# A change to a kernel

A Trainium2 kernel in Tile for eight cores. Each change is traced through the code before it is run; then its result is given, and at the end why.

## The inputs

From the reference program:

~~~python
kernel_name = 'mk_seq_preln_d1_jaxref_r8_f2696e'
_drawn_inputs = setup_float32
def setup_float32(seed: int=0):
    np.random.seed(seed)
    _w = jnp.asarray
    def _L0_attn_setup():
        import jax, jax.numpy as jnp
        import numpy as np
        NUM_HEADS = 16
        HIDDEN = 128
        HEAD = HIDDEN // NUM_HEADS
        key = jax.random.key(0)
        k1, k2 = jax.random.split(key)
        embeddings = jax.random.normal(k1, (4, 256, HIDDEN), dtype=jnp.float32)
        w_qkv = jax.random.normal(k2, (HIDDEN, 3 * HIDDEN), dtype=jnp.float32) * (1.0 / np.sqrt(HIDDEN))
        return {'embeddings': embeddings, 'w_qkv': w_qkv}
    _L0_attn_in = _L0_attn_setup()
    def _L0_ffn_setup():
        import jax, jax.numpy as jnp
        import numpy as np
        EPS = 1e-09
        key = jax.random.key(0)
        k1, k2, k3, k4 = jax.random.split(key, 4)
        B, T, H, D, E = (2, 256, 128, 128, 8)
        x = jax.random.normal(k1, (B, T, H), dtype=jnp.float32)
        gate_w = jax.random.normal(k2, (E, H), dtype=jnp.float32) * 0.02
        gate_up_proj = jax.random.normal(k3, (E, H, 2 * D), dtype=jnp.float32) * 0.02
        down_proj = jax.random.normal(k4, (E, D, H), dtype=jnp.float32) * 0.02
        return {'x': x, 'gate_w': gate_w, 'gate_up_proj': gate_up_proj, 'down_proj': down_proj}
    _L0_ffn_in = _L0_ffn_setup()
    _d = {'L0_attn_embeddings': _L0_attn_in['embeddings'], 'L0_attn_w_qkv': _L0_attn_in['w_qkv'], 'L0_ffn_gate_w': _L0_ffn_in['gate_w'], 'L0_ffn_gate_up_proj': _L0_ffn_in['gate_up_proj'], 'L0_ffn_down_proj': _L0_ffn_in['down_proj']}
    _x0 = _d['L0_attn_embeddings']
    _d['L0_attn_embeddings'] = jax.random.normal(jax.random.fold_in(jax.random.key(0), 1), (16, 512, 128), dtype=_x0.dtype)
    del _x0
    return _d
def setup_float32(seed=0):
    import zlib
    import numpy as np
    out = dict(_drawn_inputs(seed))
    spreads = {}
    factors = {'L0_ffn_gate_w': 8.0, 'L0_ffn_gate_up_proj': 8.0, 'L0_ffn_down_proj': 8.0}
    for name, (base, spread) in spreads.items():
        noise = np.random.default_rng([zlib.crc32(name.encode()), seed]).standard_normal(out[name].shape)
        drawn = base * np.exp(spread * noise) if base else spread * noise
        out[name] = jnp.asarray(drawn.astype(out[name].dtype))
    for name, factor in factors.items():
        out[name] = (out[name] * factor).astype(out[name].dtype)
    return out
def setup_inputs():
    return {k: jnp.asarray(v).astype(jnp.bfloat16) for k, v in setup_float32(0).items()}
~~~

## The kernel

This version passes the check below.

~~~python
import math
import concourse.bass as bass
from concourse import mybir
from concourse.masks import make_identity
F32 = mybir.dt.float32
BF16 = mybir.dt.bfloat16
ACT = mybir.ActivationFunctionType
ALU = mybir.AluOpType
AX = mybir.AxisListType
ENG = mybir.EngineType
NCORE = 8
H = 16
D = 8
HID = 128
NE = 8
SCALE = 1.0 / math.sqrt(128.0)
GROUPS = [list(range(8))]
F2MAX = 40.0
EPS = 1e-9
BLOCKS = [(0, 0, 2), (0, 2, 2), (1, 0, 2), (1, 2, 2)]
def input_shard_spec():
    return {"L0_attn_embeddings": (("core_a", "core_b", "hbm"), None, None)}
def kernel(tc, ins, outs):
    nc = tc.nc
    x_d = ins["L0_attn_embeddings"]
    w_d = ins["L0_attn_w_qkv"]
    gw_d = ins["L0_ffn_gate_w"]
    gu_d = ins["L0_ffn_gate_up_proj"]
    dp_d = ins["L0_ffn_down_proj"]
    out_d = outs[0]
    PSUM = bass.MemoryType.PSUM
    DRAM = bass.MemoryType.DRAM
    with (
        tc.tile_pool(name="const", bufs=1) as cp,
        tc.tile_pool(name="work", bufs=2) as wp,
        tc.tile_pool(name="pt", bufs=5) as pp,
        tc.tile_pool(name="dr", bufs=2, space=DRAM) as drp,
        tc.tile_pool(name="ps_s", bufs=2, space=PSUM) as ps_s,
        tc.tile_pool(name="ps_f", bufs=2, space=PSUM) as ps_f,
        tc.tile_pool(name="ps_o", bufs=1, space=PSUM) as ps_o,
        tc.tile_pool(name="ps_m", bufs=1, space=PSUM) as ps_m,
    ):
        x_sb = cp.tile([128, 2, 4, HID], BF16, name="x_sb")
        xr = x_d.rearrange("b (p t) h -> p b t h", t=4)
        nc.sync.dma_start(out=x_sb[:, 0], in_=xr[:, 0])
        w_sb = cp.tile([128, 384], BF16, name="w_sb")
        nc.scalar.dma_start(out=w_sb[:], in_=w_d[:, :])
        nc.sync.dma_start(out=x_sb[:, 1], in_=xr[:, 1])
        gw_sb = cp.tile([NE, HID], BF16, name="gw_sb")
        nc.sync.dma_start(out=gw_sb[:], in_=gw_d[:, :])
        gu_sb = cp.tile([128, NE, 256], BF16, name="gu_sb")
        nc.sync.dma_start(out=gu_sb[:], in_=gu_d.rearrange("e h q -> h e q"))
        dp_sb = cp.tile([128, NE, HID], BF16, name="dp_sb")
        nc.sync.dma_start(out=dp_sb[:], in_=dp_d.rearrange("e q h -> q e h"))
        warm = cp.tile([128, 512], BF16, name="warm")
        epsb = cp.tile([128, 1], F32, name="epsb")
        epsq = cp.tile([128, 1], F32, name="epsq")
        thr = cp.tile([1, 1], F32, name="thr")
        nhalf = cp.tile([128, 8], F32, name="nhalf")
        vaug = cp.tile([128, 2, 4, H, 9], BF16, name="vaug")
        vsafe = cp.tile([128, 2, 4, H, 9], BF16, name="vsafe")
        idb = cp.tile([128, 128], BF16, name="idb")
        idf = cp.tile([128, 128], F32, name="idf")
        mask = cp.tile([128, H], F32, name="mask")
        bd = cp.tile([128, H, D], F32, name="bd")
        xres = cp.tile([128, 2, 4, HID], F32, name="xres")
        nc.vector.memset(warm[:], 0.0)
        nc.vector.memset(epsb[:], 1e-5)
        nc.vector.memset(thr[:], -F2MAX)
        nc.vector.memset(nhalf[:], -0.5)
        nc.vector.memset(vaug[:, :, :, :, 8:9], 1.0)
        def head_select(t, pat):
            nc.gpsimd.memset(t, 1.0)
            nc.gpsimd.affine_select(
                out=t, in_=t, compare_op=ALU.is_ge, fill=0.0, base=0,
                pattern=[[-8, H]] + pat, channel_multiplier=1,
            )
            nc.gpsimd.affine_select(
                out=t, in_=t, compare_op=ALU.is_ge, fill=0.0, base=7,
                pattern=[[8, H]] + pat, channel_multiplier=-1,
            )
        head_select(mask[:], [])
        head_select(bd[:], [[0, D]])
        make_identity(nc, idb[:])
        nc.gpsimd.tensor_copy(xres[:, 0], x_sb[:, 0])
        nc.gpsimd.tensor_copy(xres[:, 1], x_sb[:, 1])
        kT = [cp.tile([128, 512], BF16, name=f"kT{b}") for b in range(2)]
        qT = [cp.tile([128, 512], BF16, name=f"qT{b}") for b in range(2)]
        qm = [[cp.tile([128, 512], BF16, name=f"qm{b}_{h}") for h in range(H)] for b in range(2)]
        xnT = [cp.tile([128, 512], BF16, name=f"xnT{b}") for b in range(2)]
        gwT = cp.tile([128, NE], F32, name="gwT")
        def warm_pe(n):
            for _ in range(n):
                wps = ps_s.tile([128, 512], F32, name="wps", tag="s")
                nc.tensor.matmul(wps[:], warm[:, 0:128], warm[:], start=True, stop=True)
        def guard_gram():
            gp = ps_f.tile([128, 2, 128], F32, name="gp", tag="f")
            for i in range(2):
                wi = w_sb[:, i * 128 : (i + 1) * 128]
                nc.tensor.matmul(gp[:, i], wi, wi, start=True, stop=True)
            g0 = wp.tile([128, 128], F32, name="g0")
            nc.scalar.copy(g0[:], gp[:, 0])
            return gp, g0
        def guard_norms(gp, g0):
            g1 = wp.tile([128, 128], F32, name="g1")
            nc.vector.tensor_tensor(out=g1[:], in0=g0[:], in1=gp[:, 1], op=ALU.mult)
            g2 = wp.tile([128, 128], F32, name="g2")
            gr = wp.tile([128, 1], F32, name="gr")
            nc.vector.scalar_tensor_tensor(
                out=g2[:], in0=g1[:], scalar=1.0, in1=bd[:].rearrange("p h d -> p (h d)"),
                op0=ALU.mult, op1=ALU.mult, accum_out=gr[:],
            )
            fp = ps_f.tile([1, H], F32, name="fp", tag="f")
            nc.tensor.matmul(fp[:], gr[:], mask[:], start=True, stop=True)
            return fp
        def guard_flag(fp):
            scr = wp.tile([1, H], F32, name="scr")
            flag = wp.tile([1, 1], F32, name="flag")
            nc.scalar.activation(scr[:], fp[:], ACT.Relu, bias=thr[:], accum_out=flag[:])
            return flag
        def safe_attention():
            sp = wp
            xnTs = cp.tile([128, 2, 512], BF16, name="xnTs")
            kTs = cp.tile([128, 2, 512], BF16, name="kTs")
            qTs = cp.tile([128, 2, 512], BF16, name="qTs")
            att = cp.tile([128, 2, 4, HID], F32, name="att")
            nc.gpsimd.memset(vsafe[:], 1.0)
            for b in range(2):
                for t in range(4):
                    xt = x_sb[:, b, t, :]
                    junk = sp.tile([128, HID], F32, name="junk")
                    xc = sp.tile([128, HID], F32, name="xc")
                    nm = sp.tile([128, 1], F32, name="nm")
                    var = sp.tile([128, 1], F32, name="var")
                    xn = sp.tile([128, HID], BF16, name="xns")
                    nc.scalar.activation(junk[:], xt, ACT.Copy, scale=-1.0 / HID, accum_out=nm[:])
                    nc.scalar.activation(xc[:], xt, ACT.Identity, bias=nm[:])
                    nc.scalar.activation(
                        junk[:], xc[:], ACT.Square, scale=1.0 / math.sqrt(HID), accum_out=var[:]
                    )
                    nc.gpsimd.tensor_scalar(var[:], var[:], 1e-5, None, op0=ALU.add)
                    nc.gpsimd.tensor_tensor(out=var[:], in0=var[:], in1=nhalf[:, 0:1], op=ALU.pow)
                    nc.gpsimd.tensor_scalar(xn[:], xc[:], var[:, 0:1], None, op0=ALU.mult)
                    tp = ps_m.tile([128, 128], BF16, name="tps", tag="m")
                    nc.tensor.transpose(tp[:], xn[:], idb[:])
                    nc.scalar.copy(xnTs[:, b, t * 128 : (t + 1) * 128], tp[:])
                for dst, c0 in ((qTs, 0), (kTs, 128)):
                    pr = ps_f.tile([128, 512], F32, name="prs", tag="f")
                    nc.tensor.matmul(
                        pr[:], w_sb[:, c0 : c0 + 128], xnTs[:, b, :], start=True, stop=True
                    )
                    nc.scalar.copy(dst[:, b, :], pr[:])
                vp = ps_f.tile([128, 4, H, D], F32, name="vps", tag="f")
                for t in range(4):
                    nc.tensor.matmul(
                        vp[:, t], xnTs[:, b, t * 128 : (t + 1) * 128], w_sb[:, 256:384],
                        start=True, stop=True,
                    )
                nc.scalar.copy(vsafe[:, b, :, :, 0:8], vp[:])
            with tc.For_i(0, H, 1) as h:
                for b in range(2):
                    qh = sp.tile([128, 512], BF16, name="qhs")
                    mh = sp.tile([128, 1], F32, name="mhs")
                    vh = sp.tile([128, 4, 9], BF16, name="vhs")
                    oh = sp.tile([128, 4, D], F32, name="ohs")
                    nc.gpsimd.tensor_copy(mh[:], mask[:, bass.ds(h, 1)])
                    nc.gpsimd.tensor_copy(vh[:], vsafe[:, b, :, bass.ds(h, 1), :])
                    nc.gpsimd.tensor_scalar(qh[:], qTs[:, b, :], mh[:, 0:1], None, op0=ALU.mult)
                    for t in range(4):
                        s_ps = ps_f.tile([128, 512], F32, name="sps", tag="f")
                        nc.tensor.matmul(
                            s_ps[:], qh[:, t * 128 : (t + 1) * 128], kTs[:, b, :],
                            start=True, stop=True,
                        )
                        sc = sp.tile([128, 512], F32, name="scs")
                        nc.scalar.mul(sc[:], s_ps[:], SCALE)
                        ng = sp.tile([128, 1], F32, name="ngs")
                        nc.vector.tensor_reduce(out=ng[:], in_=sc[:], op=ALU.max, axis=AX.X)
                        nc.vector.tensor_scalar(ng[:], ng[:], -1.0, None, op0=ALU.mult)
                        p = sp.tile([128, 512], BF16, name="pss")
                        nc.scalar.activation(p[:], sc[:], ACT.Exp, bias=ng[:])
                        tp = ps_m.tile([128, 512], BF16, name="tps", tag="m")
                        for kc in range(4):
                            ks = slice(kc * 128, (kc + 1) * 128)
                            nc.tensor.transpose(tp[:, ks], p[:, ks], idb[:])
                        pT = sp.tile([128, 512], BF16, name="pTs")
                        nc.scalar.copy(pT[:], tp[:])
                        op = ps_o.tile([128, 9], F32, name="ops", tag="o")
                        for kc in range(4):
                            nc.tensor.matmul(
                                op[:], pT[:, kc * 128 : (kc + 1) * 128], vh[:, kc, :],
                                start=(kc == 0), stop=(kc == 3),
                            )
                        dr = sp.tile([128, 1], F32, name="drs")
                        nc.vector.reciprocal(dr[:], op[:, 8:9])
                        nc.vector.tensor_scalar(
                            oh[:, t, :], op[:, 0:8], dr[:, 0:1], None, op0=ALU.mult
                        )
                    nc.gpsimd.tensor_copy(
                        att[:, b].rearrange("p t (h d) -> p t h d", d=D)[:, :, bass.ds(h, 1), :],
                        oh[:].unsqueeze(2),
                    )
            nc.gpsimd.tensor_tensor(out=xres[:], in0=xres[:], in1=att[:], op=ALU.add)
            nc.gpsimd.memset(w_sb[:], 0.0)
        def ln_stats(src, nt):
            st = wp.tile([128, nt, 6], F32, name=f"st{nt}")
            mv = wp.tile([128, nt, 2], F32, name=f"mv{nt}")
            for t in range(nt):
                nc.vector.bn_stats(st[:, t, :], src[:, t, :])
            for t in range(nt):
                nc.vector.bn_aggr(mv[:, t, :], st[:, t, :])
            return mv
        def ln_rstd_pool(mv, nt):
            rs = wp.tile([128, nt], F32, name=f"rs{nt}")
            nc.gpsimd.tensor_scalar(rs[:], mv[:, :, 1], 1e-5, None, op0=ALU.add)
            nc.gpsimd.tensor_tensor(out=rs[:], in0=rs[:], in1=nhalf[:, :nt], op=ALU.pow)
            return rs
        def ln_rstd_act(mv, nt):
            rs = wp.tile([128, nt], F32, name=f"rs{nt}")
            nc.scalar.activation(rs[:], mv[:, :, 1], ACT.Sqrt, bias=epsb[:])
            nc.vector.reciprocal(rs[:], rs[:])
            return rs
        def ln_apply(xn, src, mv, rs, t, eng):
            eng.tensor_scalar(
                xn, src, mv[:, t, 0:1], rs[:, t : t + 1], op0=ALU.subtract, op1=ALU.mult
            )
        class StageA:
            def __init__(self, b):
                self.b = b
            def stats(self):
                self.mv = ln_stats(x_sb[:, self.b], 4)
            def rstd(self):
                self.rs = (ln_rstd_act if self.b == 0 else ln_rstd_pool)(self.mv, 4)
            def apply(self):
                self.xn = wp.tile([128, 4, HID], BF16, name="xn")
                for t in (0, 2, 1, 3) if self.b == 0 else range(4):
                    ln_apply(
                        self.xn[:, t, :], x_sb[:, self.b, t, :], self.mv, self.rs, t,
                        nc.gpsimd if self.b == 0 and t >= 2 else nc.vector,
                    )
            def trans(self):
                tp = ps_m.tile([128, 512], BF16, name="tp", tag="m")
                for t in range(4):
                    nc.tensor.transpose(tp[:, t * 128 : (t + 1) * 128], self.xn[:, t, :], idb[:])
                self.tp = tp
            def trans_copy(self):
                nc.vector.tensor_copy(xnT[self.b][:], self.tp[:])
            def qk(self):
                b = self.b
                self.qp = ps_m.tile([128, 512], F32, name="qp", tag="m")
                nc.tensor.matmul(self.qp[:], w_sb[:, 0:128], xnT[b][:], start=True, stop=True)
                self.kp = ps_f.tile([128, 512], F32, name="kp", tag="f")
                nc.tensor.matmul(self.kp[:], w_sb[:, 128:256], xnT[b][:], start=True, stop=True)
            def q_copy(self, sl):
                nc.vector.tensor_copy(qT[self.b][:, sl], self.qp[:, sl])
            def k_copy(self, copy, sl):
                copy(kT[self.b][:, sl], self.kp[:, sl])
            def v(self):
                self.vp = ps_f.tile([128, 4, H, D], F32, name="vp", tag="f")
                for t in range(4):
                    nc.tensor.matmul(
                        self.vp[:, t], xnT[self.b][:, t * 128 : (t + 1) * 128], w_sb[:, 256:384],
                        start=True, stop=True,
                    )
            def v_copy(self):
                nc.vector.tensor_copy(vaug[:, self.b, :, :, 0:8], self.vp[:])
        LO, HI, ALL = slice(0, 256), slice(256, 512), slice(0, 512)
        def make_mask(b, h, eng, sl):
            eng.tensor_scalar(
                qm[b][h][:, sl], qT[b][:, sl], mask[:, h : h + 1], 1.0, op0=ALU.mult, op1=ALU.mult
            )
        def attn_slot(blk, i, o_ps):
            b, t0, nt = BLOCKS[blk]
            q0, nq = t0 * 128, nt * 128
            nh = 2 // nt
            heads = [i * nh + j for j in range(nh)]
            s_ps = ps_s.tile([128, nh, 4, nq], F32, name=f"s_ps{nt}", tag="s")
            for j, h in enumerate(heads):
                for kc in range(4):
                    nc.tensor.matmul(
                        s_ps[:, j, kc], kT[b][:, kc * 128 : (kc + 1) * 128],
                        qm[b][h][:, q0 : q0 + nq], start=True, stop=True,
                    )
            p = pp.tile([128, nh, 4, nq], BF16, name=f"p{nt}", tag="p")
            nc.scalar.activation(p[:], s_ps[:], ACT.Exp, scale=SCALE)
            def pv():
                for j, h in enumerate(heads):
                    for qt in range(nt):
                        for kc in range(4):
                            nc.tensor.matmul(
                                o_ps[:, qt, h, :], p[:, j, kc, qt * 128 : (qt + 1) * 128],
                                vaug[:, b, kc, h, :],
                                start=(h == 0 and qt == 0 and kc == 0), stop=(kc == 3),
                                skip_group_check=True,
                            )
            return pv
        class Post:
            def __init__(self, blk, o_ps, last):
                self.b, self.t0, self.nt = BLOCKS[blk]
                self.o_ps, self.last = o_ps, last
                self.tok = self.nt * 128
                self.ne = 2 // self.nt
                self.gu, self.tbs = {}, {}
            def norm(self):
                nt, o_ps = self.nt, self.o_ps
                rec = wp.tile([128, nt, H], F32, name=f"rec{nt}")
                nc.vector.reciprocal(rec[:], o_ps[:, :, :, 8])
                ctx = wp.tile([128, nt, H, D], F32, name=f"ctx{nt}")
                nc.vector.tensor_tensor(
                    out=ctx[:], in0=o_ps[:, :, :, 0:8],
                    in1=rec[:].unsqueeze(3).to_broadcast([128, nt, H, D]), op=ALU.mult,
                )
                self.x1 = wp.tile([128, nt, HID], F32, name=f"x1{nt}", bufs=3)
                nc.vector.tensor_tensor(
                    out=self.x1[:], in0=ctx[:].rearrange("p t h d -> p t (h d)"),
                    in1=xres[:, self.b, self.t0 : self.t0 + nt, :], op=ALU.add,
                )
                self.mv = ln_stats(self.x1, nt)
                self.rs = ln_rstd_pool(self.mv, nt)
            def ln2(self):
                nt = self.nt
                self.h2 = h2 = wp.tile([128, nt, HID], F32, name=f"h2{nt}")
                for t in range(nt):
                    ln_apply(h2[:, t, :], self.x1[:, t, :], self.mv, self.rs, t, nc.vector)
            def ln2_t(self):
                nt, h2 = self.nt, self.h2
                hp = ps_m.tile([128, nt * 128], F32, name=f"hp{nt}", tag="m")
                for t in range(nt):
                    nc.tensor.transpose(hp[:, t * 128 : (t + 1) * 128], h2[:, t, :], idf[:])
                self.h2T32 = wp.tile([128, nt * 128], F32, name=f"h2T32{nt}")
                nc.vector.tensor_copy(self.h2T32[:], hp[:])
                self.h2T = wp.tile([128, nt * 128], BF16, name=f"h2T{nt}")
                nc.vector.tensor_copy(self.h2T[:], self.h2T32[:])
            def logits(self):
                nt = self.nt
                bc = [128, nt, NE]
                lg = ps_m.tile([128, nt, NE], F32, name=f"lg{nt}", tag="m")
                for t in range(nt):
                    nc.tensor.matmul(
                        lg[:, t, :], self.h2T32[:, t * 128 : (t + 1) * 128], gwT[:],
                        start=True, stop=True,
                    )
                mx = wp.tile([128, nt], F32, name=f"mx{nt}")
                nc.vector.tensor_reduce(out=mx[:], in_=lg[:], op=ALU.max, axis=AX.X)
                self.sh = wp.tile(bc, F32, name=f"sh{nt}")
                nc.vector.tensor_tensor(
                    out=self.sh[:], in0=lg[:], in1=mx[:].unsqueeze(2).to_broadcast(bc),
                    op=ALU.subtract,
                )
            def rexp(self):
                self.pe = wp.tile([128, self.nt, NE], F32, name=f"pe{self.nt}")
                nc.scalar.activation(self.pe[:], self.sh[:], ACT.Exp)
            def route(self):
                nt, pe = self.nt, self.pe
                bc = [128, nt, NE]
                top = wp.tile([128, nt, 8], F32, name=f"top{nt}")
                for t in range(nt):
                    nc.vector.max(out=top[:, t, :], in_=pe[:, t, :])
                sm = wp.tile([128, nt], F32, name=f"sm{nt}")
                nc.vector.tensor_reduce(out=sm[:], in_=pe[:], op=ALU.add, axis=AX.X)
                e2 = wp.tile([128, nt], F32, name=f"e2{nt}")
                nc.vector.tensor_tensor(
                    out=e2[:], in0=top[:, :, 0], in1=top[:, :, 1], op=ALU.add
                )
                nc.vector.memset(top[:, :, 2:8], -1.0)
                nc.vector.scalar_tensor_tensor(
                    out=sm[:], in0=sm[:], scalar=EPS, in1=e2[:], op0=ALU.mult, op1=ALU.add
                )
                rem = wp.tile(bc, F32, name=f"rem{nt}")
                for t in range(nt):
                    nc.vector.match_replace(
                        out=rem[:, t, :], in_to_replace=top[:, t, :],
                        in_values=pe[:, t, :], imm_value=0.0,
                    )
                nc.vector.scalar_tensor_tensor(
                    out=sm[:], in0=sm[:], scalar=EPS, in1=e2[:], op0=ALU.mult, op1=ALU.add
                )
                sel = wp.tile(bc, F32, name=f"sel{nt}")
                nc.vector.tensor_tensor(out=sel[:], in0=pe[:], in1=rem[:], op=ALU.subtract)
                nc.vector.reciprocal(sm[:], sm[:])
                self.r = wp.tile([128, NE, nt], BF16, name=f"r{nt}")
                nc.vector.scalar_tensor_tensor(
                    out=self.r[:].rearrange("p e t -> p t e"), in0=sel[:], scalar=0.5,
                    in1=sm[:].unsqueeze(2).to_broadcast(bc),
                    op0=ALU.mult, op1=ALU.mult,
                )
                self.c = wp.tile([128, NE, self.tok], BF16, name=f"c{nt}")
            def rbc_dma(self):
                nt = self.nt
                rt = ps_m.tile([NE * nt, 128], BF16, name=f"rt{nt}", tag="m")
                nc.tensor.transpose(rt[:], self.r[:].rearrange("p e t -> p (e t)"), idb[:])
                rts = wp.tile([NE * nt, 128], BF16, name=f"rts{nt}")
                nc.vector.tensor_copy(rts[:], rt[:])
                rd = drp.tile([NE * nt, 128], BF16, name=f"rd{nt}")
                nc.sync.dma_start(out=rd[:], in_=rts[:])
                self.rb = wp.tile([128, NE, self.tok], BF16, name=f"rb{nt}")
                nc.sync.dma_start(
                    out=self.rb[:].rearrange("p e q -> p (e q)"),
                    in_=rd[:].rearrange("a q -> (a q)").unsqueeze(0).to_broadcast([128, NE * self.tok]),
                )
            def rbc_pe(self):
                nt = self.nt
                per = NE // nt
                self.rb = wp.tile([128, NE, self.tok], BF16, name=f"rb{nt}")
                for i in range(nt):
                    es = slice(i * per, (i + 1) * per)
                    rb = ps_s.tile([128, per, self.tok], F32, name=f"rbp{nt}", tag="s")
                    for e in range(per):
                        for t in range(nt):
                            nc.tensor.matmul(
                                rb[:, e, t * 128 : (t + 1) * 128],
                                self.r[:, i * per + e, t : t + 1].to_broadcast([128, 128]), idb[:],
                                start=True, stop=True,
                            )
                    nc.scalar.copy(self.rb[:, es, :], rb[:])
            def gu_mm(self, i, w, gu=None):
                ne, tok = self.ne, self.tok
                if w == 0:
                    if gu is None:
                        gu = ps_f.tile([128, 2, ne, tok], F32, name=f"gu{self.nt}", tag="f")[:]
                    self.gu[i] = gu
                for j in range(ne):
                    nc.tensor.matmul(
                        self.gu[i][:, w, j], gu_sb[:, i * ne + j, w * 128 : (w + 1) * 128],
                        self.h2T[:], start=True, stop=True,
                    )
            def glu(self, i):
                ne, tok, gu = self.ne, self.tok, self.gu[i]
                th = wp.tile([128, ne, tok], BF16, name="th", tag="th")
                nc.scalar.activation(th[:], gu[:, 0], ACT.Tanh, scale=0.5)
                ta = wp.tile([128, ne, tok], BF16, name="ta", tag="ta")
                nc.vector.scalar_tensor_tensor(
                    out=ta[:], in0=th[:], scalar=1.0, in1=gu[:, 0], op0=ALU.add, op1=ALU.mult
                )
                if i % 2 == 0:
                    self.tbs[i // 2] = wp.tile([128, 2, ne, tok], BF16, name="tb", tag="tb", bufs=6)
                nc.vector.tensor_tensor(
                    out=self.tbs[i // 2][:, i % 2], in0=ta[:], in1=gu[:, 1], op=ALU.mult
                )
            def group(self, i, gu=None):
                self.gu_mm(i, 0, gu)
                self.gu_mm(i, 1, gu)
                self.glu(i)
            def scale(self, i, eng):
                n = 2 * self.ne
                sl = slice(i * n, (i + 1) * n)
                eng.tensor_tensor(
                    out=self.c[:, sl, :], in0=self.tbs[i][:].rearrange("p a e q -> p (a e) q"),
                    in1=self.rb[:, sl, :], op=ALU.mult,
                )
            def down(self):
                for t in range(self.nt):
                    self.down_mm(t)
                self.emit()
            def down_mm(self, t):
                nt = self.nt
                if t == 0:
                    pool, tag = (ps_o, "o") if self.last else (ps_m, "m")
                    self.dn = pool.tile([128, nt, HID], F32, name=f"dn{nt}", tag=tag)
                dn = self.dn
                if True:
                    for e in range(NE):
                        nc.tensor.matmul(
                            dn[:, t, :], self.c[:, e, t * 128 : (t + 1) * 128], dp_sb[:, e, :],
                            start=(e == 0), stop=(e == NE - 1),
                        )
            def emit(self):
                nt, dn = self.nt, self.dn
                ob = wp.tile([128, nt * HID], BF16, name=f"ob{nt}")
                nc.vector.tensor_tensor(
                    out=ob[:], in0=self.x1[:].rearrange("p t h -> p (t h)"),
                    in1=dn[:].rearrange("p t h -> p (t h)"), op=ALU.add,
                )
                every = wp.tile([128, NCORE, nt * HID], BF16, name=f"every{nt}")
                with tc.collective(replica_groups=GROUPS, shared_outs=[every[:]], sems=1) as cc:
                    (recv,) = cc.sems
                    inc = cc.remote_dma_broadcast_einops(
                        every[:], ob[:], remote_sem=recv, repeat="R p f -> S p R f"
                    )
                    cc.wait_inc(recv, inc, acquire=[every[:]])
                ov = out_d.rearrange("(r b) (p t) h -> b p r t h", b=2, t=4)
                nc.sync.dma_start(
                    out=ov[self.b, :, :, self.t0 : self.t0 + nt, :],
                    in_=every[:].rearrange("p r (t h) -> p r t h", h=HID),
                )
        a0, a1 = StageA(0), StageA(1)
        with tc.manual_schedule():
            nc.scalar.activation(epsq[:], epsb[:], ACT.Sqrt)
            warm_pe(5)
            gp, g0 = guard_gram()
            warm_pe(3)
            a0.stats()
            fp = guard_norms(gp, g0)
            a0.rstd()
            flag = guard_flag(fp)
            warm_pe(1)
            a0.apply()
            a0.trans()
        unsafe = nc.values_load(
            flag[:].bitcast(mybir.dt.int32), engines=(ENG.PE, ENG.Activation, ENG.DVE, ENG.Pool, ENG.SP)
        )
        with tc.If(unsafe > 0):
            safe_attention()
        slots = [(blk, i) for blk in range(len(BLOCKS)) for i in range(8 * BLOCKS[blk][2])]
        pending = []
        sched = {}
        hold = set()
        def at(s, f, pri=1):
            sched.setdefault(s, []).append((pri, f))
        def run_at(s):
            for _, f in sorted(sched.pop(s, []), key=lambda e: e[0]):
                f()
        def gw():
            gwp = ps_m.tile([128, NE], BF16, name="gwp", tag="m")
            nc.tensor.transpose(gwp[:], gw_sb[:], idb[0:NE, 0:NE])
            nc.vector.tensor_copy(gwT[:], gwp[:])
        with tc.manual_schedule():
            warm_pe(2)
            a0.trans_copy()
            a0.qk()
            warm_pe(2)
            a0.k_copy(nc.scalar.copy, LO)
            a0.k_copy(nc.scalar.copy, HI)
            a0.q_copy(LO)
            make_mask(0, 0, nc.vector, LO)
            make_mask(0, 1, nc.vector, LO)
            make_identity(nc, idf[:])
            at(0, lambda: (a0.v(), a0.q_copy(HI), make_mask(0, 2, nc.vector, LO), make_mask(0, 3, nc.vector, LO), a0.v_copy()))
            for h in range(4, H):
                at(h - 3, lambda h=h: make_mask(0, h, nc.vector, LO))
            at(1, a1.stats)
            at(2, a1.rstd)
            at(4, a1.apply)
            at(5, a1.trans)
            at(6, a1.trans_copy)
            at(7, a1.qk)
            at(8, lambda: a1.q_copy(ALL))
            at(9, lambda: a1.k_copy(nc.vector.tensor_copy, ALL))
            at(10, a1.v)
            at(11, a1.v_copy)
            at(12, gw)
            for h in range(H):
                at(3 + h // 2, lambda h=h: make_mask(0, h, nc.gpsimd, HI))
                at(11 + h, lambda h=h: make_mask(1, h, nc.gpsimd, ALL))
            for s, (blk, i) in enumerate(slots):
                nt = BLOCKS[blk][2]
                if i == 0:
                    o_ps = ps_o.tile([128, nt, H, 9], F32, name=f"o_ps{nt}", tag="o")
                pv = attn_slot(blk, i, o_ps)
                pending.append(pv)
                n = 0 if s in hold else 1 if len(pending) < 4 else 2
                while n and len(pending) > 2:
                    pending.pop(0)()
                    n -= 1
                run_at(s)
                if i == 8 * nt - 1 and blk < len(BLOCKS) - 1:
                    P = Post(blk, o_ps, nt == 1)
                    hold.update({s + 3, s + 4})
                    at(s + 2, P.norm, 0)
                    at(s + 5, P.ln2, 0)
                    at(s + 6, P.ln2_t, 0)
                    at(s + 8, P.logits, 0)
                    at(s + 9, P.rexp)
                    at(s + 10, P.route)
                    nu = 4 * nt
                    for g in range(nu):
                        k = s + 7 + (5 * g) // 4
                        at(k, lambda P=P, g=g: P.gu_mm(g, 0))
                        at(k, lambda P=P, g=g: P.gu_mm(g, 1))
                        at(k + 1, lambda P=P, g=g: P.glu(g))
                    if nt == 2:
                        at(s + 12, P.rbc_dma)
                        for g in range(nu // 2):
                            at(s + 20 + g, lambda P=P, g=g: P.scale(g, nc.gpsimd))
                        for t in range(nt):
                            at(s + 25 + t, lambda P=P, t=t: P.down_mm(t))
                        at(s + 25 + nt, P.emit)
                    else:
                        at(s + 11, P.rbc_pe)
                        for g in range(nu // 2):
                            at(s + 12 + g, lambda P=P, g=g: P.scale(g, nc.vector))
                        at(s + 12 + nu // 2, P.down)
            s += 1
            P = Post(len(BLOCKS) - 1, o_ps, True)
            nu = 4 * P.nt
            at(s, lambda: [pv() for pv in pending], 0)
            at(s, P.norm, 0)
            at(s + 1, P.ln2, 0)
            at(s + 1, P.ln2_t, 0)
            at(s + 2, P.logits)
            at(s + 3, P.rexp)
            for g in range(nu):
                at(s + 2 + g, lambda g=g: P.group(g), 0)
            at(s + 4, P.route)
            at(s + 5, P.rbc_pe)
            for g in range(nu // 2):
                at(s + 2 + nu + g, lambda g=g: P.scale(g, nc.vector))
            at(s + 2 + nu + nu // 2, P.down)
            for s in sorted(sched):
                run_at(s)
~~~

## The check

Each version is built for the chip and then run in the instruction-level simulator with its race detector on. The run must end, and the outputs must be finite and agree with the reference within bounds. A version can fail by a data race, a semaphore race, a deadlock, NaN or inf, wrong values, a read of memory that it has not written, or a refusal by the build. The simulator fills memory that was never written with NaN and refuses most reads of bytes that still belong to an earlier tile. Tile gives a tile its slot at its first write; tiles of one tag take their slots in the order in which the code first writes them, while other ready work may be reordered; a deadlock over slots is found when the kernel is built.

## Change 1, to the kernel above

~~~diff
--- before.py
+++ after.py
@@ -300,7 +300,7 @@
                 self.o_ps, self.last = o_ps, last
                 self.tok = self.nt * 128
                 self.ne = 2 // self.nt
-                self.gu, self.tbs = {}, {}
+                self.gu, self.gs, self.gm, self.tbs = {}, {}, {}, {}
             def norm(self):
                 nt, o_ps = self.nt, self.o_ps
                 rec = wp.tile([128, nt, H], F32, name=f"rec{nt}")
@@ -322,24 +322,31 @@
                 self.h2 = h2 = wp.tile([128, nt, HID], F32, name=f"h2{nt}")
                 for t in range(nt):
                     ln_apply(h2[:, t, :], self.x1[:, t, :], self.mv, self.rs, t, nc.vector)
-            def ln2_t(self):
+            def ln2_t(self, ts):
                 nt, h2 = self.nt, self.h2
-                hp = ps_m.tile([128, nt * 128], F32, name=f"hp{nt}", tag="m")
-                for t in range(nt):
+                if 0 in ts:
+                    self.hp = ps_m.tile([128, nt * 128], F32, name=f"hp{nt}", tag="m")
+                hp = self.hp
+                for t in ts:
                     nc.tensor.transpose(hp[:, t * 128 : (t + 1) * 128], h2[:, t, :], idf[:])
-                self.h2T32 = wp.tile([128, nt * 128], F32, name=f"h2T32{nt}")
-                nc.vector.tensor_copy(self.h2T32[:], hp[:])
-                self.h2T = wp.tile([128, nt * 128], BF16, name=f"h2T{nt}")
-                nc.vector.tensor_copy(self.h2T[:], self.h2T32[:])
-            def logits(self):
+                if nt - 1 in ts:
+                    self.h2T32 = wp.tile([128, nt * 128], F32, name=f"h2T32{nt}")
+                    nc.vector.tensor_copy(self.h2T32[:], hp[:])
+                    self.h2T = wp.tile([128, nt * 128], BF16, name=f"h2T{nt}")
+                    nc.vector.tensor_copy(self.h2T[:], self.h2T32[:])
+            def logits(self, ts):
                 nt = self.nt
                 bc = [128, nt, NE]
-                lg = ps_m.tile([128, nt, NE], F32, name=f"lg{nt}", tag="m")
-                for t in range(nt):
+                if 0 in ts:
+                    self.lg = ps_m.tile([128, nt, NE], F32, name=f"lg{nt}", tag="m")
+                lg = self.lg
+                for t in ts:
                     nc.tensor.matmul(
                         lg[:, t, :], self.h2T32[:, t * 128 : (t + 1) * 128], gwT[:],
                         start=True, stop=True,
                     )
+                if nt - 1 not in ts:
+                    return
                 mx = wp.tile([128, nt], F32, name=f"mx{nt}")
                 nc.vector.tensor_reduce(out=mx[:], in_=lg[:], op=ALU.max, axis=AX.X)
                 self.sh = wp.tile(bc, F32, name=f"sh{nt}")
@@ -387,7 +394,7 @@
                 self.c = wp.tile([128, NE, self.tok], BF16, name=f"c{nt}")
             def rbc_dma(self):
                 nt = self.nt
-                rt = ps_m.tile([NE * nt, 128], BF16, name=f"rt{nt}", tag="m")
+                rt = ps_f.tile([NE * nt, 128], BF16, name=f"rt{nt}", tag="f")
                 nc.tensor.transpose(rt[:], self.r[:].rearrange("p e t -> p (e t)"), idb[:])
                 rts = wp.tile([NE * nt, 128], BF16, name=f"rts{nt}")
                 nc.vector.tensor_copy(rts[:], rt[:])
@@ -424,23 +431,29 @@
                         self.gu[i][:, w, j], gu_sb[:, i * ne + j, w * 128 : (w + 1) * 128],
                         self.h2T[:], start=True, stop=True,
                     )
-            def glu(self, i):
+            def glu_mul(self, i):
                 ne, tok, gu = self.ne, self.tok, self.gu[i]
-                th = wp.tile([128, ne, tok], BF16, name="th", tag="th")
-                nc.scalar.activation(th[:], gu[:, 0], ACT.Tanh, scale=0.5)
-                ta = wp.tile([128, ne, tok], BF16, name="ta", tag="ta")
+                if i % 2 == 0:
+                    self.gs[i // 2] = wp.tile([128, 2, ne, tok], BF16, name="gs", tag="gs", bufs=4)
+                    self.gm[i // 2] = wp.tile([128, 2, ne, tok], BF16, name="gm", tag="gm", bufs=4)
+                gs, gm = self.gs[i // 2][:, i % 2], self.gm[i // 2][:, i % 2]
+                nc.vector.tensor_copy(gs, gu[:, 0])
+                nc.vector.tensor_tensor(out=gm, in0=gs, in1=gu[:, 1], op=ALU.mult)
+            def glu(self, j):
+                ne, tok = self.ne, self.tok
+                th = wp.tile([128, 2, ne, tok], BF16, name="th", tag="th", bufs=3)
+                nc.scalar.activation(th[:], self.gs[j][:], ACT.Tanh, scale=0.5)
+                self.tbs[j] = wp.tile([128, 2, ne, tok], BF16, name="tb", tag="tb", bufs=6)
                 nc.vector.scalar_tensor_tensor(
-                    out=ta[:], in0=th[:], scalar=1.0, in1=gu[:, 0], op0=ALU.add, op1=ALU.mult
-                )
-                if i % 2 == 0:
-                    self.tbs[i // 2] = wp.tile([128, 2, ne, tok], BF16, name="tb", tag="tb", bufs=6)
-                nc.vector.tensor_tensor(
-                    out=self.tbs[i // 2][:, i % 2], in0=ta[:], in1=gu[:, 1], op=ALU.mult
+                    out=self.tbs[j][:], in0=th[:], scalar=1.0, in1=self.gm[j][:],
+                    op0=ALU.add, op1=ALU.mult,
                 )
             def group(self, i, gu=None):
                 self.gu_mm(i, 0, gu)
                 self.gu_mm(i, 1, gu)
-                self.glu(i)
+                self.glu_mul(i)
+                if i % 2:
+                    self.glu(i // 2)
             def scale(self, i, eng):
                 n = 2 * self.ne
                 sl = slice(i * n, (i + 1) * n)
@@ -450,20 +463,18 @@
                 )
             def down(self):
                 for t in range(self.nt):
-                    self.down_mm(t)
+                    self.down_mm(t, 0, NE)
                 self.emit()
-            def down_mm(self, t):
+            def down_mm(self, t, e0, e1):
                 nt = self.nt
-                if t == 0:
-                    pool, tag = (ps_o, "o") if self.last else (ps_m, "m")
+                if t == 0 and e0 == 0:
+                    pool, tag = (ps_s, "s") if self.last else (ps_m, "m")
                     self.dn = pool.tile([128, nt, HID], F32, name=f"dn{nt}", tag=tag)
-                dn = self.dn
-                if True:
-                    for e in range(NE):
-                        nc.tensor.matmul(
-                            dn[:, t, :], self.c[:, e, t * 128 : (t + 1) * 128], dp_sb[:, e, :],
-                            start=(e == 0), stop=(e == NE - 1),
-                        )
+                for e in range(e0, e1):
+                    nc.tensor.matmul(
+                        self.dn[:, t, :], self.c[:, e, t * 128 : (t + 1) * 128], dp_sb[:, e, :],
+                        start=(e == 0), stop=(e == NE - 1),
+                    )
             def emit(self):
                 nt, dn = self.nt, self.dn
                 ob = wp.tile([128, nt * HID], BF16, name=f"ob{nt}")
@@ -558,23 +569,32 @@
                     hold.update({s + 3, s + 4})
                     at(s + 2, P.norm, 0)
                     at(s + 5, P.ln2, 0)
-                    at(s + 6, P.ln2_t, 0)
-                    at(s + 8, P.logits, 0)
+                    for t in range(nt):
+                        at(s + 6 + t, lambda P=P, t=t: P.ln2_t([t]), 0)
+                        at(s + 8 + t, lambda P=P, t=t: P.logits([t]), 0)
                     at(s + 9, P.rexp)
-                    at(s + 10, P.route)
+                    at(s + 10, P.route, 2)
                     nu = 4 * nt
                     for g in range(nu):
-                        k = s + 7 + (5 * g) // 4
-                        at(k, lambda P=P, g=g: P.gu_mm(g, 0))
-                        at(k, lambda P=P, g=g: P.gu_mm(g, 1))
-                        at(k + 1, lambda P=P, g=g: P.glu(g))
-                    if nt == 2:
-                        at(s + 12, P.rbc_dma)
+                        k = s + 9 + (5 * g) // 4
+                        at(k, lambda P=P, g=g: (P.gu_mm(g, 0), P.gu_mm(g, 1), P.glu_mul(g)))
+                        if g % 2:
+                            at(k + 1, lambda P=P, g=g: P.glu(g // 2))
+                    if blk == len(BLOCKS) - 2 and nt == 2:
+                        P.last = True
+                        at(s + 13, P.rbc_dma)
+                        for g in range(nu // 2):
+                            at(s + 19, lambda P=P, g=g: P.scale(g, nc.vector), 3)
+                        at(s + 20, P.down, 3)
+                    elif nt == 2:
+                        at(s + 13, P.rbc_dma)
                         for g in range(nu // 2):
                             at(s + 20 + g, lambda P=P, g=g: P.scale(g, nc.gpsimd))
                         for t in range(nt):
-                            at(s + 25 + t, lambda P=P, t=t: P.down_mm(t))
-                        at(s + 25 + nt, P.emit)
+                            for j in range(4):
+                                k = s + 25 + 4 * t + j
+                                at(k, lambda P=P, t=t, j=j: P.down_mm(t, 2 * j, 2 * j + 2))
+                        at(s + 33, P.emit)
                     else:
                         at(s + 11, P.rbc_pe)
                         for g in range(nu // 2):
@@ -586,8 +606,8 @@
             at(s, lambda: [pv() for pv in pending], 0)
             at(s, P.norm, 0)
             at(s + 1, P.ln2, 0)
-            at(s + 1, P.ln2_t, 0)
-            at(s + 2, P.logits)
+            at(s + 1, lambda: P.ln2_t(list(range(P.nt))), 0)
+            at(s + 2, lambda: P.logits(list(range(P.nt))))
             at(s + 3, P.rexp)
             for g in range(nu):
                 at(s + 2 + g, lambda g=g: P.group(g), 0)
~~~

### Trace

1. Hunks in order.
- `__init__` adds dicts `gs` and `gm`.
- `ln2_t(ts)` and `logits(ts)` are split per token tile; `hp` and `lg` (pool `ps_m`, tag "m", one slot) are kept on `self` between calls.
- `rbc_dma` moves `rt` from tag "m" to `ps_f` tag "f" (two slots).
- `glu_mul` is new; `glu` now covers a pair. Tags `gs` and `gm` get 4 slots, `th` gets 3, and `ta` is gone.
- `down_mm(t, e0, e1)` is split by expert; a last block's `dn` goes to `ps_s` tag "s".
- The schedule moves `gu_mm`, `route`, `rbc_dma`, `scale`, `down_mm` and `emit`, and adds a branch for block 2.
- The tail call sites pass lists.

2. Slot numbers. All four blocks have nt=2, so each has 16 slots and the last slots are s=15, 31, 47 and 63; the tail starts at 64. For block 0: norm 17, ln2 20, `ln2_t` 21 and 22, `logits` 23 and 24, rexp 24, route 25, `rbc_dma` 28, scale 35 to 38, `down_mm` 40 to 47, emit 48. Block 1 adds 16: hp 37 and 38, lg 39 and 40, `rbc_dma` 44, down 56 to 63, emit 64. Block 2: hp 53 and 54, lg 55 and 56, `rbc_dma` 60, scale 66, down 67. Block 3: norm 64, hp 65, lg 66.

3. Does the single "m" slot deadlock, with `dn` now held for nine slots? Block 0's `dn` is first written at 40 and last read by `emit` at 48. Block 1's `logits([1])` is also at 40, but with priority 0 against 1 for `down_mm`; `run_at` sorts by priority, so `mx` and `sh` read `lg` before `dn` is written. The next "m" user after 40 is block 2's `hp` at 53. `rt` of block 1 at 44 would have landed inside the hold, but it now reads `rt = ps_f.tile(`. For block 1's `dn`, 56 to 64: block 2's `logits([1])` at 56 precedes it by priority, `rt` at 60 is in "f", and block 3's `hp` is at 65. Emit at 64 has priority 1 and the tail's norm at 64 has priority 0, but norm takes no "m" tile. Early users (a1 at 5 to 9, `gwp` at 12) end before 21. No overlap of lifetimes exists among these.

4. Does anything take "m" between the halves of `hp` or `lg`? For block 0, 21 to 24 holds only these. For block 1, 37 to 40 comes before `dn`. `hp` is copied out at the second half, one slot before `lg` is first written. Clean.

5. Is `h2T` written before `gu_mm`? It is written when `nt - 1 in ts`, at s+7, and the first `gu_mm` is at `k = s + 9`. In the tail `list(range(P.nt))` gives [0, 1] at 65, and `group(0)` runs at 66. `h2T32` precedes `logits` likewise, and `gwT` is written at 12.

6. The GLU by hand. k offsets for g=0..7 are 9, 10, 11, 12, 14, 15, 16, 17. For g=0 `gs[0]` and `gm[0]` are created and half 0 is written; g=1 writes half 1 at s+10; `glu(0)` runs at s+11 and reads both. g=3 gives `glu(1)` at 13; g=7 gives `glu(3)` at 18. Every byte of `gs[j][:]` and `gm[j][:]` is written first. In the tail `group` calls `glu(i // 2)` only for odd i, after `glu_mul(i)`.

7. Are the operands legal and the values the same? `tensor_copy(gs, gu[:, 0])` reads PSUM into SBUF; the next op has `gs` in SBUF and `gu[:, 1]` in PSUM, so one PSUM input, as the Trainium skill's PSUM page requires of a VectorE instruction. Shapes are all [128, 1, 256]. The result (tanh(g/2)+1)·(g·u) equals the former ((tanh(g/2)+1)·g)·u up to bf16 rounding; the factor 0.5 remains in `route`. Rounding g to bf16 before tanh adds an error of the same order as the former `th` and `ta` rounding. Values hold.

8. Tag "f": each `gu` is 2·256·4 = 2 KiB, one bank. `glu_mul` follows its two `gu_mm` calls in the same lambda, so each tile's last read is printed before the next one's allocation. `rt` at s+13 falls between g=3 and g=4 and is read at once by `rts`. With program order kept in `manual_schedule`, the waits point only backwards. The transpose output matches its bf16 input, and its 128 columns make whole words, so the 2-byte pair rule does no harm.

9. Is the interrupted accumulation of `dn` harmed? `dn[:, 0]` starts at e=0 in slot 40 and ends at e=7 in slot 43; `dn[:, 1]` starts at 44. By the Trainium skill's PSUM page a starting matmul clears bits of the whole bank but not data, so the finished group 0 is kept. Matmuls issued between (scores, `gu`, pv) lie in other tiles and so other banks. Correct sums.

10. Block 2's branch. `glu(3)` is at 47+18=65, scale at 66 with priority 3, `down` at 67 with priority 3. `r` comes from route at 57, which needs `pe` from 56; `rb` from 60. `dn` in "s" follows the last score tile at 63 and is read by `emit` inside `down`; `rbc_pe` of block 3 uses "s" at 69. Bank total stays 4+2+1+1 = 8.

11. Longer lifetimes in SBUF. `x1` has 3 slots: block 0 from 17 to 48, block 1 from 33 to 64, block 2 from 49 to 67, block 3 from 64. At 64 blocks 1, 2 and 3 are live, which is exactly three; block 0 was released at 48. `tb` has 6: block 2 takes four by 65, read at 66, and block 3's first is at 67. `c` and `rb` have two: block 3's `rb` at 69 reuses block 1's, last read at 54. `gs` and `gm` are read within a few slots. Growth is about 9 KiB against a footprint that is well below 208 KiB.

12. Late binding: scheduled lambdas in the loop bind `P=P, g=g, t=t, j=j`. The tail's unbound `P` is never reassigned. No `at` targets a slot already popped.

13. The emits now come at 48, 64, 67 and about 78, in block order. `every` has two slots, and its third use follows the first one's store through tile dependencies and the collective's unchanged `acquire`. The handshake internals are not printed; the diff alters only when it runs, identically on each core.

14. Weighing: no fault was met. The riskiest new access is the long-held `dn` in the single "m" slot, closed by `rt = ps_f.tile(` and by the priority 0 on `P.logits([t])`; next is `x1` with three live tiles in three slots. The forecast is a pass, with slight doubt over the collective's new timing.

Verdict before the run: it passes the check (chance of passing: 87 in 100).

### Result

The version passed the check.

## Why change 1 passed

A near version deadlocked:

~~~text
concourse.bass_interp.DeadlockException: Deadlock detected!
Tile hp2_2147 (needed by I-2148, InstMatmult from kernel.py::331) is waiting for a slot of tag 'm' of pool 'ps_m' (bufs=1); all of that tag's slots are held by dn2_1926.
If the tiles on a line above must be live at the same time, raise bufs= for their tag or give some of them another tag.
Core 0, ins I-2149, InstMatmult from kernel.py::331 deadlocked waiting for instruction I-2148, InstMatmult from kernel.py::331 to start in instruction I-2149
Core 0, ins I-2151, InstTensorCopy from kernel.py::334 deadlocked waiting for instruction I-2149, InstMatmult from kernel.py::331 to complete in instruction I-2151
[cut]
~~~

From that version to this one:

~~~diff
--- before.py
+++ after.py
@@ -469,5 +469,5 @@
                 nt = self.nt
                 if t == 0 and e0 == 0:
-                    pool, tag = (ps_o, "o") if self.last else (ps_m, "m")
+                    pool, tag = (ps_s, "s") if self.last else (ps_m, "m")
                     self.dn = pool.tile([128, nt, HID], F32, name=f"dn{nt}", tag=tag)
                 for e in range(e0, e1):
@@ -581,13 +581,19 @@
                         if g % 2:
                             at(k + 1, lambda P=P, g=g: P.glu(g // 2))
-                    if nt == 2:
+                    if blk == len(BLOCKS) - 2 and nt == 2:
+                        P.last = True
                         at(s + 13, P.rbc_dma)
                         for g in range(nu // 2):
-                            at(s + 21 + g, lambda P=P, g=g: P.scale(g, nc.gpsimd))
+                            at(s + 19, lambda P=P, g=g: P.scale(g, nc.vector), 3)
+                        at(s + 20, P.down, 3)
+                    elif nt == 2:
+                        at(s + 13, P.rbc_dma)
+                        for g in range(nu // 2):
+                            at(s + 20 + g, lambda P=P, g=g: P.scale(g, nc.gpsimd))
                         for t in range(nt):
                             for j in range(4):
-                                k = s + 26 + 4 * t + j
+                                k = s + 25 + 4 * t + j
                                 at(k, lambda P=P, t=t, j=j: P.down_mm(t, 2 * j, 2 * j + 2))
-                        at(s + 34, P.emit)
+                        at(s + 33, P.emit)
                     else:
                         at(s + 11, P.rbc_pe)
~~~

The one slot of `ps_m` tag "m" was the likeliest place to break. Splitting `down_mm` over eight slots keeps `dn` in it until `emit` has read it.

For block 1, s is 31. The lines `k = s + 25 + 4 * t + j` and `at(s + 33, P.emit)` give `down_mm` at 56 to 63 and `emit` at 64. The tail's `at(s + 1, lambda: P.ln2_t(list(range(P.nt))), 0)` writes block 3's `hp` at 65. `dn` is therefore read out one slot earlier.

The near version had `k = s + 26 + 4 * t + j` and `at(s + 34, P.emit)`, which puts block 1's `emit` at 65 with priority 1. `ln2_t` stands at 65 with priority 0, and `run_at` sorts by priority, so `hp` came first. Its transpose I-2148 waited for the slot held by dn2_1926, which by this count is block 1's. The copy I-2151 waited on I-2149, and the `emit` that would free the slot is written after that copy, likely behind it on the Vector queue (the message is cut).

The rule comes from the message, the stated slot order and the order kept in `manual_schedule`: where that order puts a tile's last read behind work that waits for the next tile of its one-slot tag, the last read must be written before that next first write. Moving `emit` one slot earlier meets it. The block 2 branch and the pool of a last block's `dn` differ too, but they leave block 1's `dn` and block 3's `hp` where they were.

On a chip. No chip run of this version is shown, and a pass in the simulator leaves that open.

The trace in hindsight. The forecast was right. Step 3 decided it: `emit` at 64, block 3's `hp` at 65, with the priorities weighed. Step 14 quoted `rt = ps_f.tile(` and the priority of `logits` as the closing lines, whereas `at(s + 33, P.emit)` is, among the lines that differ from the near version, the one that removes its deadlock.

Step 3 has one false count: "a1 at 5 to 9". Tag "m" is used by a1 from `trans` at 5 to the read in `a1.q_copy(ALL)` at 8; slot 9 reads `kp`, which has tag "f". The conclusion stands. The remaining counts hold on recount.

Step 13 leaned on `acquire` for the reuse of `every`, which is more than it gives: it makes this core's own later accesses wait for the count and does not by itself hold back a peer's write. Step 13 left the handshake internals open; the pass settles that doubt for the simulator only.

To carry over. When a PSUM tile in a one-slot tag is held over more slots of a hand-written schedule, compare the slot and priority of its last read with the next first write of that tag for every block, including the separately scheduled tail.
